# A change to a kernel

A Trainium2 kernel in raw Bass. Each change is traced through the code before it is run; then its result is given, and at the end why.

## The inputs

From the reference program:

~~~python
kernel_name = 'mk_gnn_preln_d4_gnn_r32_34ef06'
~~~

The reference program's inputs, by name, type and shape:

~~~text
x: float32 [3125, 256]
src: int32 [53125]
dst: int32 [53125]
edge_attr_4: float32 [53125, 4]
edge_attr_64: float32 [53125, 64]
L0_gnn_gamma: float32 [256]
L0_gnn_beta: float32 [256]
L0_gnn_W1: float32 [256, 256]
L0_gnn_a_src1: float32 [4, 64]
L0_gnn_a_dst1: float32 [4, 64]
L0_gnn_b1: float32 [256]
L0_gnn_W2: float32 [256, 256]
L0_gnn_a_src2: float32 [8, 32]
L0_gnn_a_dst2: float32 [8, 32]
L0_gnn_b2: float32 [256]
L0_gnn_Wu: float32 [512, 256]
L0_gnn_bu: float32 [256]
L1_gnn_mlp_w: float32 [5, 512, 256]
L1_gnn_mlp_b: float32 [5, 256]
L1_gnn_ew1: float32 [5, 1, 128]
L1_gnn_ew2: float32 [5, 3, 128]
L1_gnn_bn_g: float32 [5, 256]
L1_gnn_bn_b: float32 [5, 256]
L2_gnn_W: float32 [256, 256]
L2_gnn_b: float32 [256]
L3_gnn_W1: float32 [256, 576]
L3_gnn_b1: float32 [256]
L3_gnn_W2: float32 [256, 256]
L3_gnn_b2: float32 [256]
L3_gnn_W_ih: float32 [768, 256]
L3_gnn_b_ih: float32 [768]
L3_gnn_W_hh: float32 [768, 256]
L3_gnn_b_hh: float32 [768]
~~~

## The kernel

This version passes the check below. Parts that the changes do not touch are left out, as marked.

~~~python
from contextlib import ExitStack
import numpy as np
import concourse.bass as bass
from concourse import mybir
F32 = mybir.dt.float32
F16 = mybir.dt.float16
BF16 = mybir.dt.bfloat16
I32 = mybir.dt.int32
U32 = mybir.dt.uint32
ALU = mybir.AluOpType
ACT = mybir.ActivationFunctionType
AX = mybir.AxisListType
ET = mybir.EngineType
P = 128
# ... lines 15 to 21 left out
U = 4
GR = 128
NB = 4
S = GR * NB
# ... lines 26 to 42 left out
HW = 16
# ... lines 44 to 75 left out
        self.engine, self.semaphore, self.base, self.n = engine, semaphore, 0, 0
# ... lines 77 to 102 left out
    _, values = nc.values_load_multi_w_load_instructions(
        table[0:1, bass.ds(at, count)], engines=[engine], min_val=0, max_val=top,
        skip_runtime_bounds_check_because="the table is clamped to this range when it is made")
    return values
def program(nc, a, out):
    top = ExitStack()
    with top:
        def sb(name, shape, dt, ctx=top):
            return ctx.enter_context(nc.sbuf_tensor(name, shape, dt))
        def ps(name, shape, dt, ctx):
            return ctx.enter_context(nc.psum_tensor(name, shape, dt))
# ... lines 114 to 134 left out
        iota_bf = sb("iota_bf", [P, P], BF16)
        ident_bf = sb("ident_bf", [P, P], BF16)
# ... lines 137 to 162 left out
        mask = sb("mask", [P, 2, 2 * P], BF16, early)
# ... lines 164 to 188 left out
        with ExitStack() as ctx:
# ... lines 190 to 198 left out
            hist = ps("hist", [P, NT], F32, ctx)
# ... lines 200 to 203 left out
            with nc.Block() as block:
# ... lines 205 to 225 left out
                def _(dve):
# ... lines 227 to 230 left out
                    o.did(nc.vector.tensor_copy(iota_bf[:], iota_i[:]))
# ... lines 232 to 235 left out
                    o.did(nc.vector.tensor_scalar(ident_bf[:], iota_row[:], pidx[:, 0:1], None, ALU.is_equal))
# ... lines 237 to 242 left out
                    with dve.Fori(0, HJ // HB) as b:
                        with_slot = bass.ds(b % 2, 1)
                        dve.wait_ge(hots_used, b + 1)
                        nc.vector.tensor_tensor(
                            lo_hot[:, with_slot].rearrange("p o j n -> p (o j) n"),
                            iota_bf[0:HP].unsqueeze(1).broadcast_to([HP, HB, P]),
                            lo_f[:, bass.ds(b * HB, HB)].unsqueeze(2).broadcast_to([HP, HB, P]), ALU.is_equal)
                        nc.vector.tensor_tensor(
                            hi_hot[:, with_slot].rearrange("p o j n -> p (o j) n"),
                            iota_bf[0:HP, 0:NT].unsqueeze(1).broadcast_to([HP, HB, NT]),
# ... lines 253 to 331 left out
        with ExitStack() as ctx:
# ... lines 333 to 370 left out
            sums = ps("c_sums", [P, 512], F32, ctx)
            first_all = ps("c_first_all", [P, 512], F32, ctx)
# ... lines 373 to 377 left out
            few = ps("few", [P, 512], F32, ctx)
            turned = [ps(f"turned{i}", [P, 512], F32, ctx) for i in range(4)]
# ... lines 380 to 387 left out
            with nc.Block() as block:
# ... lines 389 to 462 left out
                def _(dve):
# ... lines 464 to 512 left out
                    o.did(nc.vector.memset(mask[:, 0, P:], 1.0))
                    o.did(nc.vector.memset(mask[:, 1, 0:P], LATE))
                    o.did(TS(mask[:, 0, 0:P], lower[:], LATE - 1.0, 1.0, ALU.mult, ALU.add))
                    o.did(TS(mask[:, 1, P:], lower[:], LATE - 1.0, 1.0, ALU.mult, ALU.add))
# ... lines 517 to 544 left out
                    for c in range(PRE):
                        if c >= 4:
                            o.need(n - 3)
                        n = o.did(nc.vector.scalar_tensor_tensor(
                            pre_same[:, c % 4, :], pre_rep[:, c // 4, c % 4 // 2 * (2 * P):(c % 4 // 2 + 1) * (2 * P)], key_raw[:, c:c + 1],
                            mask[:, c % 2, :], ALU.is_equal, ALU.mult, accum_out=number_pre[:, c:c + 1]))
# ... lines 551 to 599 left out
        with ExitStack() as ctx:
# ... lines 601 to 608 left out
            p_zT = [ps(f"p_zT{i}", [P, 2, P], F32, ctx) for i in range(2)]
            p_h = [ps(f"p_h{i}", [P, HD], F32, ctx) for i in range(2)]
            p_s = [ps(f"p_s{i}", [P, 2 * HW], F32, ctx) for i in range(2)]
            p_b = ps("p_b", [1, 1024], F32, ctx)
# ... lines 613 to 708 left out
                            take(t + 1)
                        dve.wait_ge(tabs_ps, t + 1)
                        own = acc[:, t, 0:SUMS].rearrange("p (h c) -> p h c", h=HW)
                        nc.vector.tensor_tensor(own[:, :, 0:HEAD - 1], p_h[t % 2][:].rearrange("p (h c) -> p h c", h=HW),
                                                bw_rep[:, 0:HD].rearrange("p (h c) -> p h c", h=HW), ALU.add)
                        nc.vector.tensor_tensor(own[:, :, HEAD - 1], p_s[t % 2][:, 0:HW], bw_rep[:, HD:HD + HW], ALU.add)
                        nc.vector.tensor_copy(acc[:, t, SUMS:], dinv[:, t:t + 1].broadcast_to([P, ROW - SUMS]))
                        nc.vector.tensor_tensor(tab[:, t, 0:HW], p_s[t % 2][:, HW:], bw_rep[:, HD + HW:], ALU.add).then_inc(score_out, 1)
                    nc.vector.tensor_tensor(x_sb[:], x_sb[:], h0[:], ALU.add).then_inc(x_sum, 1)
                @block.sync
                def _(sp):
                    for t in range(NT):
                        sp.wait_ge(score_out, t + 1)
                        sp.dma_start(att_dram[t * P:(t + 1) * P, :], acc[:, t, :]).then_inc(rows_out, 16)
                    sp.wait_ge(rows_out, 16 * NT)
        with_h0.close()
        end_stage()
        def rounds(engine, work):
            for k in range(4):
                work(k, k, 0)
            with engine.Fori(1, GROUPS // 4 - 1) as i:
                for k in range(4):
                    work(i * 4 + k, k, i)
            for k in range(4):
                work(GROUPS - 4 + k, k, GROUPS // 4 - 1)
        def within(j, ahead):
            return not isinstance(j, int) or j + ahead < GROUPS
        with ExitStack() as ctx:
            wu = sb("wu", [P, 4, D], F32, ctx)
            brow = sb("brow", [P, HD + D], F32, ctx)
            c_in = sem("c_in")
            with ExitStack() as inner:
                idx = [sb(f"idx{r}", [P, U], I32, inner) for r in range(4)]
                rows = [sb(f"rows{r}", [P, U, ROW], F32, inner) for r in range(4)]
                number = [sb(f"number{r}", [P, 4], F16, inner) for r in range(4)]
                place = [sb(f"place{r}", [P, 2, 2], I32, inner) for r in range(4)]
                hot = [sb(f"hot{r}", [P, U, P], F32, inner) for r in range(4)]
                away = sb("away", [P, U, P], F32, inner)
                apart = sb("apart", [P, U, P], F32, inner)
                scores = sb("scores", [P, U * HW], F32, inner)
                pen = [sb(f"pen{q}", [U * HW, P], F32, inner) for q in range(2)]
                run = sb("run", [U * HW, P], F32, inner)
                rhs = sb("rhs", [P, U, HW + 1], F32, inner)
                dl_rep = [sb(f"dl_rep{q}", [P, U, P], F32, inner) for q in range(2)]
                hotT = sb("hotT", [P, U, P], F32, inner)
                key_rep = [sb(f"key_rep{q}", [P, 4, P], F32, inner) for q in range(2)]
                same = sb("same", [P, 4, 2 * P], BF16, inner)
                place_f = sb("place_f", [P, 2, 2], F32, inner)
                zz = sb("zz", [P, U, HW], F32, inner)
                absent = sb("absent", [P, U], F32, inner)
                found = sb("found", [P, U, HW], F32, inner)
                best = sb("best", [P, HW], F32, inner)
                fall = [sb(f"fall{q}", [P, HW], F32, inner) for q in range(2)]
                scale = [sb(f"scale{q}", [P, HW], F32, inner) for q in range(2)]
                p_in = ps("p_in", [U * HW, P], F32, inner)
                p_run = ps("p_run", [P, U, HW], F32, inner)
                p_top = ps("p_top", [P, U, HW + 1], F32, inner)
                p_tab = ps("p_tab", [P, U, 2 * HW], F32, inner)
                p_out = [ps(f"p_out{q}", [P, 2, 512], F32, inner) for q in range(2)]
                rows_in = [sem(f"a_rows_in{r}") for r in range(4)]
                rep_in = [sem(f"a_rep_in{q}") for q in range(2)]
                (idx_ready, scores_ready, turned_in, run_ready, run_turned, rhs_ready, hot_ready, away_ready, tops, fall_ready, hi_ready,
                 scale_ready, hotT_ready, tab_ready, arg_ready, weight_ready, msg_ready, sums_ready, added, place_ready,
                 keys_used, apart_ready, g_order) = (sem("a_" + x) for x in (
                     "idx_ready", "scores_ready", "turned_in", "run_ready", "run_turned", "rhs_ready", "hot_ready", "away_ready", "tops",
                     "fall_ready", "hi_ready", "scale_ready", "hotT_ready", "tab_ready", "arg_ready", "weight_ready", "msg_ready",
                     "sums_ready", "added", "place_ready", "keys_used", "apart_ready", "order"))
                def heads(ap):
                    return ap.rearrange("p (h c) -> p h c", h=HW)
                def slots(r):
                    return rows[r][:, :, 0:SUMS].rearrange("p u (h c) -> p u h c", h=HW)[:, :, :, HEAD - 1]
                with nc.Block() as block:
                    @block.sync
                    def _(sp):
                        def work(g, k, i):
                            q = k % 2
                            first, n = PARTS[k]
                            if not (isinstance(g, int) and g < 2):
                                sp.wait_ge(keys_used, g - 1)
                                sp.wait_ge(hotT_ready, g - 1)
                                sp.nop().then_inc(waits_passed, 1)
                            for u in range(U):
                                sp.dma_start(pen[q][u * HW:(u + 1) * HW, :],
                                             pen_dram[bass.ds(g * (U * P) + u * P, P)].partition_broadcast(HW)).then_inc(rep_in[q], 16)
                            sp.dma_start(dl_rep[q][:], dl_dram[bass.ds(g * U, U), :].partition_broadcast(P)).then_inc(rep_in[q], 16)
                            sp.dma_start(key_rep[q][:, 0:n, :].rearrange("p u e -> p (u e)"),
                                         key_dram[bass.ds(i * (BODY * P) + (PRE + first) * P, n * P)].partition_broadcast(P)).then_inc(rep_in[q], 16)
                        rounds(sp, work)
                        sp.dma_start(wu[:], a["Wu"].rearrange("(k p) d -> p k d", k=4)).then_inc(c_in, 16)
                        for name, w in (("b1", slice(0, 256)), ("b2", slice(256, HD)), ("bu", slice(HD, HD + D))):
                            sp.dma_start(brow[:, w], a[name].partition_broadcast(P)).then_inc(c_in, 16)
                    @block.scalar
                    def _(act):
                        def indices(g, r):
                            nc.scalar.copy(idx[r][:], src_step[:, bass.ds(g * U, U)]).then_inc(idx_ready, 1)
                        def take_scores(g, r, i):
                            act.wait_ge(rows_in[r], i * 64 + 64)
                            if not (isinstance(g, int) and g == 0):
                                act.wait_ge(turned_in, g)
                            nc.scalar.copy(scores[:].rearrange("p (u h) -> p u h", u=U), slots(r)).then_inc(scores_ready, 1)
                        def edge_hot(g, r):
                            if not (isinstance(g, int) and g < 4):
                                act.wait_ge(sums_ready, g - 3)
                            if not (isinstance(g, int) and g == 0):
                                act.wait_ge(hot_ready, g)
                            for u in range(U):
                                m = nc.scalar.activation(away[:, u, :], iota_row[:], ACT.Abs, bias=column(dl_step, g * U + u), scale=-1.0)
                            m.then_inc(away_ready, 1)
                            act.wait_ge(away_ready, g + 1)
                            nc.scalar.activation(hot[r][:], away[:], ACT.Relu, bias=1.0, scale=-1.0).then_inc(hot_ready, 1)
                        def node_hot(g, q, n):
# ... lines 820 to 824 left out
                            nc.scalar.activation(hotT[:], apart[:], ACT.Relu, bias=1.0, scale=-1.0).then_inc(hotT_ready, 1)
# ... lines 826 to 848 left out
                                              ).then_inc(blank_out, 16)
                        for g in range(4):
                            indices(g, g)
                        edge_hot(0, 0)
                        edge_hot(1, 1)
                        node_hot(0, 0, 0)
                        take_scores(0, 0, 0)
                        take_scores(1, 1, 0)
                        rescale(0, 0)
                        rounds(act, work)
                    @block.gpsimd
                    def _(pool):
                        def gather(r, u):
                            nc.gpsimd.indirect_dma_start(
                                rows[r][:, u, :], None, att_dram,
                                bass.IndirectOffsetOnAxis(ap=idx[r][:, u:u + 1].bitcast(U32), axis=0)).then_inc(rows_in[r], 16)
                        def pair(r, n, before):
                            pool.wait_ge(placed, before * 16)
                            pool.nop().then_inc(waits_passed, 1)
                            for c in range(2):
                                nc.gpsimd.indirect_dma_start(
                                    count_dram, bass.IndirectOffsetOnAxis(ap=place[r][:, n, c:c + 1].bitcast(U32), axis=0),
                                    number[r][:, 2 * n + c:2 * n + c + 1], None, compute_op=ALU.add).then_inc(placed, 16)
                        def work(j, k, i):
                            ahead = within(j, 3)
                            r, before = (k + 3) % 4, i * BODY + PRE + PARTS[k][0]
                            pool.wait_ge(place_ready, j + 1)
                            if k % 2 == 0:
                                pair(k, 0, before)
                            if ahead:
                                pool.wait_ge(idx_ready, j + 4)
                                if not is_first(j):
                                    pool.wait_ge(sums_ready, j)
                                pool.nop().then_inc(waits_passed, 1)
                                gather(r, 0)
                                if k % 2 == 0:
                                    gather(r, 1)
                            if k % 2 == 0:
                                pair(k, 1, before + 2)
                            else:
                                pair(k, 0, before)
                                if ahead:
                                    gather(r, 1)
                            if ahead:
                                gather(r, 2)
                                gather(r, 3)
                        for g in range(3):
                            pool.wait_ge(idx_ready, g + 1)
                            for u in range(U):
                                gather(g, u)
                        rounds(pool, work)
                        pool.wait_ge(placed, CH * 16)
                        pool.wait_ge(blank_out, 16)
                    @block.tensor
                    def _(pe):
                        def turn(g):
                            pe.wait_ge(scores_ready, g + 1)
                            if not is_first(g):
                                pe.wait_ge(run_ready, g)
                            pe.nop().then_inc(waits_passed, 1)
                            nc.tensor.transpose(p_in[:], scores[:], ident[:]).then_inc(turned_in, 1)
                        def turn_back(g):
                            pe.wait_ge(run_ready, g + 1)
                            if not is_first(g):
                                pe.wait_ge(rhs_ready, g)
                            nc.tensor.matmul(p_run[:].rearrange("p u h -> p (u h)"), run[:], ident[0:U * HW, 0:U * HW],
                                             start=True, stop=True).then_inc(run_turned, 1)
                        def node_tops(g, r):
                            pe.wait_ge(rhs_ready, g + 1)
                            pe.wait_ge(hot_ready, g + 1)
                            if not is_first(g):
                                pe.wait_ge(hi_ready, g)
                            for u in range(U):
                                m = nc.tensor.matmul(p_top[:, u, :], hot[r][:, u, :], rhs[:, u, :], start=True, stop=True)
                            m.then_inc(tops, 1)
                        def look_up(g, tile):
                            pe.wait_ge(hotT_ready, g + 1)
                            pe.wait_ge(hi_ready, g + 1)
                            if not is_first(g):
                                pe.wait_ge(arg_ready, g)
                            for u in range(U):
                                m = nc.tensor.matmul(p_tab[:, u, :], hotT[:, u, :],
                                                     tab[:, bass.ds(tile, 1), :].rearrange("p o h -> p (o h)"), start=True, stop=True)
                            m.then_inc(tab_ready, 1)
                        def add_up(j, k, u):
                            q = k % 2
                            pe.wait_ge(msg_ready, j * U + u + 1)
                            for side in range(2):
                                m = nc.tensor.matmul(p_out[q][:, side, 0:HALF], hot[k][:, u, :], rows[k][:, u, side * HALF:(side + 1) * HALF],
                                                     start=(u == 0), stop=(u == U - 1))
                            if u == U - 1:
                                m.then_inc(sums_ready, 1)
                        def work(j, k, tiles):
                            if within(j, 1):
                                turn(j + 1)
                                turn_back(j + 1)
                                node_tops(j + 1, (k + 1) % 4)
                            if not (isinstance(j, int) and j < 2):
                                pe.wait_ge(added, j - 1)
                            for u in range(U - 1):
                                add_up(j, k, u)
                            if within(j, 1):
                                look_up(j + 1, tiles[k])
                            add_up(j, k, U - 1)
                        def body(i, last):
                            tiles = read_registers(nc, group_table, i * 4 + 1, 3 if last else 4, ET.PE, NT - 1)
                            for k in range(4):
                                work(i * 4 + k, k, tiles)
                        turn(0)
                        turn_back(0)
                        node_tops(0, 0)
                        look_up(0, read_registers(nc, group_table, 0, 1, ET.PE, NT - 1)[0])
                        body(0, False)
                        with pe.Fori(1, GROUPS // 4 - 1) as i:
                            body(i, False)
                        body(GROUPS // 4 - 1, True)
                    @block.vector
                    def _(dve):
                        o = Order(dve, g_order)
                        TT, TS, STT = nc.vector.tensor_tensor, nc.vector.tensor_scalar, nc.vector.scalar_tensor_tensor
                        lo, hi = tab[:, :, 0:HW], tab[:, :, HW:]
                        own_slots = acc[:, :, 0:SUMS].rearrange("p t (h c) -> p t h c", h=HW)[:, :, :, HEAD - 1]
                        o.link(TT(hi, own_slots, lo, ALU.add))
                        o.did(nc.vector.memset(own_slots, 1.0))
                        o.did(nc.vector.memset(acc[:, :, SUMS:], 0.0))
                        o.link(STT(hi, hi, 0.2, hi, ALU.mult, ALU.max))
                        def flat(ap):
                            return ap.rearrange("p o s -> p (o s)")
                        def over(ap, n):
                            return ap.unsqueeze(2).broadcast_to([P, HW, n])
                        def run_up(g, q, i):
                            dve.wait_ge(rep_in[q], i * 96 + 96)
                            dve.wait_ge(turned_in, g + 1)
                            nc.vector.tensor_tensor_scan(run[:], pen[q][:], p_in[:], -BIG, ALU.add, ALU.max).then_inc(run_ready, 1)
                        def run_ends(g):
                            grp = bass.ds(g * U, U)
                            dve.wait_ge(run_turned, g + 1)
                            TS(rhs[:, :, HW], last_step[:, grp], PRESENT, None, ALU.mult)
                            TT(rhs[:, :, 0:HW], p_run[:], last_step[:, grp].unsqueeze(2).broadcast_to([P, U, HW]), ALU.mult).then_inc(rhs_ready, 1)
                        def no_edge(g):
                            dve.wait_ge(tops, g + 1)
                            return TS(absent[:], p_top[:, :, HW], -PRESENT, None, ALU.add)
                        def node_max():
                            return TT(found[:], p_top[:, :, 0:HW], absent[:].unsqueeze(2).broadcast_to([P, U, HW]), ALU.add)
                        def group_max():
                            return nc.vector.tensor_reduce(best[:], found[:].rearrange("p u h -> p h u"), AX.X, ALU.max)
                        def with_own(tile):
                            return TT(best[:], best[:], flat(tab[:, bass.ds(tile, 1), 0:HW]), ALU.add)
                        def bent():
                            return STT(best[:], best[:], 0.2, best[:], ALU.mult, ALU.max)
                        def top_of(tile):
                            return TT(best[:], best[:], flat(tab[:, bass.ds(tile, 1), HW:]), ALU.max)
                        def falls(g, q, tile):
                            TT(fall[q][:], flat(tab[:, bass.ds(tile, 1), HW:]), best[:], ALU.subtract).then_inc(fall_ready, 1)
                        def new_top(g, tile):
                            dve.wait_ge(fall_ready, g + 1)
                            TT(flat(tab[:, bass.ds(tile, 1), HW:]), best[:], best[:], ALU.max).then_inc(hi_ready, 1)
                        def alike(g, k, i, n):
# ... lines 1007 to 1009 left out
                            one = STT(same[:, n, :], key_rep[k % 2][:, n // 2 * 2:n // 2 * 2 + 2, :].rearrange("p u e -> p (u e)"),
                                      column(key_raw, i * BODY + (PRE + first + n)), mask[:, n % 2, :], ALU.is_equal, ALU.mult,
# ... lines 1012 to 1135 left out
            with ExitStack() as inner:
# ... lines 1137 to 1140 left out
                p_val = [ps(f"p_val{v}", [P, 4, P], F32, inner) for v in range(2)]
                p_uni = [ps(f"p_uni{v}", [P, D], F32, inner) for v in range(2)]
# ... lines 1143 to 1147 left out
                p_fold = [ps(f"p_fold{v}", [P, 2 * D], F32, inner) for v in range(3)]
# ... lines 1149 to 1151 left out
                p_feat = ps("p_feat", [4 * NT, P], F32, inner)
# ... lines 1153 to 1156 left out
                with nc.Block() as block:
# ... lines 1158 to 1209 left out
                    def _(act):
                        act.wait_ge(feat_turned, 1)
                        nc.scalar.copy(feat[:, 0, :], p_feat[:]).then_inc(feat_high, 1)
                        act.wait_ge(feat_low, 1)
                        nc.scalar.mul(feat[:, 1, :], feat_rest[:], LO).then_inc(feat_ready, 1)
                        for t in range(NT + 2):
# ... lines 1216 to 1218 left out
                            if t >= 2:
# ... lines 1220 to 1222 left out
                                nc.scalar.copy(valT[:, (t - 2) % 5], p_val[t % 2][:]).then_inc(valT_ready, 1)
                        act.wait_ge(fold_ready, 1)
                        for m in range(2):
                            nc.scalar.copy(folded[:, m, 0:2 * D], p_fold[m][:])
                        nc.scalar.copy(folded[:, :, 2 * D:], p_fold[2][:].rearrange("p (m d) -> p m d", m=2)).then_inc(fold_taken, 1)
                        act.wait_ge(fold_ready, 2)
                        nc.scalar.copy(folded_bias[:, 0:2 * D], p_val[0][0:1].rearrange("p k d -> p (k d)"))
                        nc.scalar.copy(folded_bias[:, 2 * D:], p_val[1][0:1, 0:2].rearrange("p k d -> p (k d)")).then_inc(fold_taken, 1)
# ... lines 1231 to 1268 left out
        with ExitStack() as ctx:
# ... lines 1270 to 1276 left out
            p_hi = [ps(f"p_hi{m}", [P, W], F32, ctx) for m in range(2)]
            p_lo = [ps(f"p_lo{m}", [P, W], F32, ctx) for m in range(2)]
            p_new = [ps(f"p_new{m}", [P, W], F32, ctx) for m in range(2)]
            p_turn = [ps(f"l_p_turn{v}", [P, 2, P], F32, ctx) for v in range(2)]
# ... lines 1281 to 1380 left out
            with nc.Block() as block:
# ... lines 1382 to 1449 left out
                def _(act):
# ... lines 1451 to 1464 left out
                    with act.Fori(0, LAYERS) as l:
                        act.wait_ge(scales_ready, l + 1)
                        norm_piece(0)
                        for t in range(NT + 1):
                            if t % PT == 0 and t // PT + 2 == NT // PT:
                                edge_weights = ewT[:, bass.ds(l, 1)].rearrange("p o k c -> p (o k) c")
                                nc.scalar.copy(hT[:, :, FEAT:FEAT + 4], edge_weights)
# ... lines 1472 to 1551 left out
        with ExitStack() as ctx:
# ... lines 1553 to 1565 left out
            p_turn = [ps(f"g_p_turn{v}", [P, 2, P], F32, ctx) for v in range(2)]
            p_prod = [ps(f"g_p_prod{v}", [P, D], F32, ctx) for v in range(2)]
            p_conv = [ps(f"g_p_conv{v}", [P, 2, D], F32, ctx) for v in range(2)]
# ... lines 1569 to 1580 left out
            with nc.Block() as block:
# ... lines 1582 to 1610 left out
                def _(act):
                    apply_tiles(x_sb, hx, applied)
                    for t in range(NT + 1):
                        if t < NT:
                            act.wait_ge(hw_ready, t + 1)
                            nc.scalar.copy(hw_parts[:, t, 0, :], hx[:, t, :]).then_inc(high_ready, 1)
# ... lines 1617 to 1710 left out
        with ExitStack() as ctx:
# ... lines 1712 to 1718 left out
            with ExitStack() as inner:
                row_parts = sb("row_parts", [P, NT, 3, D], BF16, inner)
                attr_w = sb("attr_w", [P, D], F32, inner)
                with ExitStack() as inmost:
# ... lines 1723 to 1726 left out
                    p_turn = [ps(f"m_p_turn{v}", [P, 2, P], F32, inmost) for v in range(2)]
                    p_parts = [[ps(f"m_p_parts{v}{n}", [P, D], F32, inmost) for n in range(2)] for v in range(2)]
# ... lines 1729 to 1731 left out
                    with nc.Block() as block:
# ... lines 1733 to 1758 left out
                            for t in range(NT):
                                if t + 1 < NT:
                                    turn(t + 1)
                                pe.wait_ge(taken, t + 1)
                                if t >= 2:
                                    pe.wait_ge(row_ready, t - 1)
                                    pe.wait_ge(col_ready, t - 1)
                                for n in range(2):
                                    for k in range(2):
                                        r = nc.tensor.matmul(p_parts[t % 2][n][:], h3T[:, k, t * P:(t + 1) * P], node_w[:, 2 * n + k, :],
                                                             start=(k == 0), stop=(k == 1))
                                r.then_inc(products, 1)
                        @block.scalar
                        def _(act):
                            apply_tiles(x_sb, h3, applied)
                            for t in range(NT + 1):
                                if t < NT:
                                    act.wait_ge(products, t + 1)
                                    nc.scalar.copy(col_part[:, t, :], p_parts[t % 2][1][:]).then_inc(col_ready, 1)
                                    act.wait_ge(row_ready, t + 1)
                                    nc.scalar.copy(row_parts[:, t, 0, :], row_f[:, t % 4, :]).then_inc(high_ready, 1)
                                if t >= 1:
                                    act.wait_ge(rest_ready, t)
                                    nc.scalar.copy(row_parts[:, t - 1, 1, :], row_f[:, (t - 1) % 4, :]).then_inc(mid_ready, 1)
                        @block.vector
                        def _(dve):
                            def take(t):
                                dve.wait_ge(turned, t + 1)
                                nc.vector.tensor_copy(h3T[:, :, t * P:(t + 1) * P], p_turn[t % 2][:]).then_inc(taken, 1)
                            take(0)
                            dve.wait_ge(m_in, 64)
                            for t in range(NT + 2):
                                if t + 1 < NT:
                                    take(t + 1)
                                if t < NT:
                                    dve.wait_ge(products, t + 1)
                                    nc.vector.tensor_tensor(row_f[:, t % 4, :], p_parts[t % 2][0][:], m_brow[:], ALU.add).then_inc(row_ready, 1)
                                if 1 <= t <= NT:
                                    dve.wait_ge(high_ready, t)
                                    own = row_f[:, (t - 1) % 4, :]
                                    nc.vector.tensor_tensor(own, own, row_parts[:, t - 1, 0, :], ALU.subtract).then_inc(rest_ready, 1)
                                if t >= 2:
                                    dve.wait_ge(mid_ready, t - 1)
                                    nc.vector.tensor_tensor(row_parts[:, t - 2, 2, :], row_f[:, (t - 2) % 4, :], row_parts[:, t - 2, 1, :], ALU.subtract)
                group_rows = [sb(f"m_group_rows{q}", [P, U, REC], I32, inner) for q in range(4)]
                attrs = [sb(f"m_attrs{q}", [P, U, ED], F32, inner) for q in range(2)]
                ends = [rows[:, :, ED:ED + ENDS] for rows in group_rows]
                idx = [sb(f"m_idx{q}", [P, 4], I32, inner) for q in range(2)]
                col_rows = [sb(f"col_rows{q}", [P, 4, D], F32, inner) for q in range(2)]
                msg = [sb(f"m_msg{q}", [P, 4, D], F32, inner) for q in range(2)]
                turn_hot = [sb(f"turn_hot{q}", [P, 4, P], BF16, inner) for q in range(2)]
                sum_hot = [sb(f"sum_hot{q}", [P, 4, P], F32, inner) for q in range(2)]
                hotT = [sb(f"m_hotT{q}", [P, 4, P], BF16, inner) for q in range(2)]
                attrT = [sb(f"attrT{q}", [P, 2, P], F32, inner) for q in range(2)]
                local = [sb(f"m_local{q}", [P, 4], F32, inner) for q in range(2)]
                p_hotT = ps("p_hotT", [P, 4, P], BF16, inner)
                p_attrT = ps("p_attrT", [P, 2, P], F32, inner)
                p_pre = [ps(f"p_pre{q}", [P, 2, 2, D], F32, inner) for q in range(2)]
                p_sum = [ps(f"p_sum{v}", [P, 2, D], F32, inner) for v in range(2)]
                (idx_ready, turn_hot_ready, sum_hot_ready, hotT_ps, attrT_ps, turned_sb, pre_done, pre_added, msg_ready, sums_ready,
                 added, local_ready) = (sem("e_" + x) for x in (
                     "idx_ready", "turn_hot_ready", "sum_hot_ready", "hotT_ps", "attrT_ps", "turned_sb", "pre_done", "pre_added", "msg_ready",
                     "sums_ready", "added", "local_ready"))
                rows_in = [sem(f"e_rows_in{q}") for q in range(2)]
                group_in = [sem(f"e_group_in{q}") for q in range(4)]
                attrs_ready = sem("e_attrs_ready")
                def two_pairs(engine, pair_of):
                    def both(j):
                        pair_of(j * 2, 2, j)
                        pair_of(j * 2 + 1, 0, j + 1)
                    looped(engine, (GL // 2 - 1) // 2, both)
                with nc.Block() as block:
                    @block.sync
                    def _(sp):
                        def load(g, slot):
                            sp.dma_start(group_rows[slot][:], rec_dram[bass.ds(g * (U * P), U * P), :].rearrange("(p u) c -> p u c", u=U)
                                         ).then_inc(group_in[slot], 16)
                        def load_over(g, slot):
                            sp.wait_ge(idx_ready, g - 1)
                            sp.wait_ge(local_ready, g - 1)
                            sp.wait_ge(attrs_ready, g - 1)
                            sp.nop().then_inc(waits_passed, 1)
                            load(g, slot)
                        for g in range(4):
                            load(g, g)
                        with sp.Fori(1, GL // 4) as j:
                            for slot in range(4):
                                load_over(j * 4 + slot, slot)
                        for g in range(GL // 4 * 4, GL):
                            load_over(g, g % 4)
                    @block.gpsimd
                    def _(pool):
                        def gather(g, q):
                            pool.wait_ge(idx_ready, g + 3)
                            pool.wait_ge(pre_added, g + 1)
                            pool.nop().then_inc(waits_passed, 1)
                            for u in range(4):
                                nc.gpsimd.indirect_dma_start(
                                    col_rows[q][:, u, :], None, col_dram,
                                    bass.IndirectOffsetOnAxis(ap=idx[q][:, u:u + 1].bitcast(U32), axis=0)).then_inc(rows_in[q], 16)
                        def pair_of(i):
                            gather(i * 2, 0)
                            gather(i * 2 + 1, 1)
                        looped(pool, GL // 2, pair_of)
                    @block.tensor
                    def _(pe):
                        pe.nop().then_inc(attrT_ps, 2)
                        def turn(g, q, slot, n):
                            pe.wait_ge(attrs_ready, g + 3)
                            pe.wait_ge(turned_sb, g)
                            for v in range(2):
                                r = nc.tensor.transpose(p_attrT[:, v, :], attrs[q][:, 2 * v:2 * v + 2, :].rearrange("p u c -> p (u c)"), ident[:])
                            r.then_inc(attrT_ps, 1)
                            pe.wait_ge(turn_hot_ready, g + 1)
                            for u in range(4):
                                r = nc.tensor.transpose(p_hotT[:, u, :], turn_hot[q][:, u, :], ident_bf[:])
                            r.then_inc(hotT_ps, 1)
                        def products(g, q, i, tiles):
                            pe.wait_ge(turned_sb, g + 1)
                            pe.wait_ge(pre_added, g + 1)
                            for v in range(2):
                                for half in range(2):
                                    own = slice(half * ED, (half + 1) * ED)
                                    nc.tensor.matmul(p_pre[q][:, half, v, :], attrT[q][own, v, :], attr_w[own, :],
                                                     start=(v == 0), stop=False, skip_group_check=True)
                            for u in range(4):
                                for n in range(3):
                                    r = nc.tensor.matmul(p_pre[q][:, u % 2, u // 2, :], hotT[q][:, u, :],
                                                         row_parts[:, bass.ds(tiles[u], 1), n, :].rearrange("p o d -> p (o d)"),
                                                         start=False, stop=(u >= 2 and n == 2), skip_group_check=True)
                            r.then_inc(pre_done, 1)
                        def add_up(g, q):
                            pe.wait_ge(msg_ready, g + 1)
                            pe.wait_ge(sum_hot_ready, g + 1)
                            for v in range(2):
                                pe.wait_ge(added, g * 4 + 2 * v + 2)
                                for u in range(2):
                                    r = nc.tensor.matmul(p_sum[v][:, u, :], sum_hot[q][:, 2 * v + u, :], msg[q][:, 2 * v + u, :], start=True, stop=True)
                                r.then_inc(sums_ready, 1)
                        def pair_of(i, slot, n):
                            tiles = read_registers(nc, by_src_table, i * 8 + 4, 8, ET.PE, NT - 1)
                            products(i * 2 + 1, 1, i, tiles[0:4])
                            turn(i * 2 + 2, 0, slot, n)
                            add_up(i * 2, 0)
                            products(i * 2 + 2, 0, i + 1, tiles[4:8])
                            turn(i * 2 + 3, 1, slot + 1, n)
                            add_up(i * 2 + 1, 1)
                        turn(0, 0, 0, 0)
                        products(0, 0, 0, read_registers(nc, by_src_table, 0, 4, ET.PE, NT - 1))
                        turn(1, 1, 1, 0)
                        two_pairs(pe, pair_of)
                        products(GL - 1, 1, GL // 2 - 1, read_registers(nc, by_src_table, SL - 4, 4, ET.PE, NT - 1))
                        add_up(GL - 2, 0)
                        add_up(GL - 1, 1)
                    @block.scalar
                    def _(act):
                        act.nop().then_inc(idx_ready, 2)
                        act.nop().then_inc(attrs_ready, 2)
                        def pack(g, q, slot, n):
                            act.wait_ge(group_in[slot], n * 16 + 16)
                            if not (isinstance(g, int) and g < 2):
                                act.wait_ge(attrT_ps, g + 1)
                            nc.scalar.copy(attrs[q][:], group_rows[slot][:, :, 0:ED].bitcast(F32)).then_inc(attrs_ready, 1)
                        def prepare(g, q, i, slot, n):
                            act.wait_ge(group_in[slot], n * 16 + 16)
                            if i is not None:
                                act.wait_ge(rows_in[q], i * 64)
                            nc.scalar.copy(idx[q][:], ends[slot][:, :, 0:1].rearrange("p u o -> p (u o)")).then_inc(idx_ready, 1)
                            act.wait_ge(attrT_ps, g + 3)
                            if i is not None:
                                act.wait_ge(pre_done, g - 1)
                            nc.scalar.copy(attrT[q][:], p_attrT[:])
                            act.wait_ge(hotT_ps, g + 1)
                            nc.scalar.copy(hotT[q][:], p_hotT[:]).then_inc(turned_sb, 1)
                        def finish(g, q):
                            act.wait_ge(pre_added, g + 3)
                            nc.scalar.activation(msg[q][:], msg[q][:], ACT.Relu).then_inc(msg_ready, 1)
                        def widen_hot(g, q):
                            act.wait_ge(turn_hot_ready, g + 1)
                            if not (isinstance(g, int) and g < 2):
                                act.wait_ge(sums_ready, g * 2 - 2)
                            nc.scalar.copy(sum_hot[q][:], turn_hot[q][:]).then_inc(sum_hot_ready, 1)
                        def pair_of(i, slot, n):
                            finish(i * 2, 0)
                            pack(i * 2 + 2, 0, slot, n)
                            widen_hot(i * 2 + 1, 1)
                            prepare(i * 2 + 2, 0, i + 1, slot, n)
                            finish(i * 2 + 1, 1)
                            pack(i * 2 + 3, 1, slot + 1, n)
                            widen_hot(i * 2 + 2, 0)
                            prepare(i * 2 + 3, 1, i + 1, slot + 1, n)
                        pack(0, 0, 0, 0)
                        pack(1, 1, 1, 0)
                        prepare(0, 0, None, 0, 0)
                        widen_hot(0, 0)
                        prepare(1, 1, None, 1, 0)
                        two_pairs(act, pair_of)
                        finish(GL - 2, 0)
                        widen_hot(GL - 1, 1)
                        finish(GL - 1, 1)
                    @block.vector
                    def _(dve):
                        TT, TS = nc.vector.tensor_tensor, nc.vector.tensor_scalar
                        dve.nop().then_inc(pre_added, 2)
                        dve.nop().then_inc(added, 4)
                        dve.nop().then_inc(local_ready, 2)
                        def choose(g, q, i, slot, n):
                            dve.wait_ge(group_in[slot], n * 16 + 16)
                            if i is not None:
                                dve.wait_ge(sum_hot_ready, g - 1)
                            TT(local[q][:], ends[slot][:, :, 1:2].rearrange("p u o -> p (u o)"), by_src_first[:, bass.ds(g * 4, 4)], ALU.subtract).then_inc(local_ready, 1)
                            dve.wait_ge(local_ready, g + 3)
                            if i is not None:
                                dve.wait_ge(hotT_ps, g - 1)
                            for u in range(4):
                                r = TS(turn_hot[q][:, u, :], iota_bf[:], local[q][:, u:u + 1], None, ALU.is_equal)
                            r.then_inc(turn_hot_ready, 1)
                        def banked(ap):
                            return ap[:].rearrange("p (v h) d -> p h v d", h=2)
                        def sum_parts(g, q, i):
                            dve.wait_ge(rows_in[q], i * 64 + 64)
                            dve.wait_ge(pre_done, g + 1)
                            if not is_first(g):
                                dve.wait_ge(sums_ready, g * 2 - 2)
                            for half in range(2):
                                r = TT(banked(msg[q])[:, half], banked(col_rows[q])[:, half], p_pre[q][:, half], ALU.add)
                            r.then_inc(pre_added, 1)
                        def add_sums(g, q, tiles):
                            for u in range(4):
# ... lines 1988 to 2019 left out
            p_t = [ps(f"u_p_t{q}", [P, 2, P], F32, ctx) for q in range(2)]
            p_rz = [ps(f"u_p_rz{q}", [P, 2 * D], F32, ctx) for q in range(2)]
            p_n = [ps(f"u_p_n{q}", [P, 2 * D], F32, ctx) for q in range(2)]
# ... lines 2023 to 2034 left out
            with nc.Block() as block:
# ... lines 2036 to 2082 left out
                def _(act):
                    act.nop().then_inc(gates_ps, 1)
                    act.nop().then_inc(copies, 1)
                    def take_state(t, q):
                        nc.scalar.copy(hslot[q][:], h3T[:, :, bass.ds(t * P, P)]).then_inc(slot_ready, 1)
                    def take_sums(t, q):
                        act.wait_ge(turns, t + 1)
                        nc.scalar.copy(aggT[q][:], p_t[q][:]).then_inc(copies, 1)
# ... lines 2091 to 2175 left out
~~~

## The check

Each version is built for the chip and then run in the instruction-level simulator with its race detector on. The run must end, and the outputs must be finite and agree with the reference within bounds. A version can fail by a data race, a semaphore race, a deadlock, NaN or inf, wrong values, a read of memory that it has not written, or a refusal by the build. The simulator fills memory that was never written with NaN and refuses most reads of bytes that still belong to an earlier tile.

## Change 1, to the kernel above

~~~diff
--- before.py
+++ after.py
@@ -760,7 +760,8 @@
                 best = sb("best", [P, HW], F32, inner)
                 fall = [sb(f"fall{q}", [P, HW], F32, inner) for q in range(2)]
                 scale = [sb(f"scale{q}", [P, HW], F32, inner) for q in range(2)]
-                p_in = ps("p_in", [U * HW, P], F32, inner)
+                p_scores = ps("p_scores", [P, 4 * P], F32, inner)
+                p_in, p_spare = p_scores[0:U * HW, 0:P], p_scores[:, P:]
                 p_run = ps("p_run", [P, U, HW], F32, inner)
                 p_top = ps("p_top", [P, U, HW + 1], F32, inner)
                 p_tab = ps("p_tab", [P, U, 2 * HW], F32, inner)
@@ -901,6 +902,9 @@
                         pool.wait_ge(blank_out, 16)
                     @block.tensor
                     def _(pe):
+                        def keep_clock(n):
+                            for _ in range(n):
+                                nc.tensor.matmul(p_spare, ident_bf[:], mask[:].rearrange("p a b -> p (a b)")[:, 0:3 * P], start=True, stop=True)
                         def turn(g):
                             pe.wait_ge(scores_ready, g + 1)
                             if not is_first(g):
@@ -941,15 +945,20 @@
                         def work(j, k, tiles):
                             if within(j, 1):
                                 turn(j + 1)
+                                keep_clock(2)
                                 turn_back(j + 1)
+                                keep_clock(2)
                                 node_tops(j + 1, (k + 1) % 4)
                             if not (isinstance(j, int) and j < 2):
                                 pe.wait_ge(added, j - 1)
                             for u in range(U - 1):
+                                keep_clock(2)
                                 add_up(j, k, u)
                             if within(j, 1):
                                 look_up(j + 1, tiles[k])
+                            keep_clock(2)
                             add_up(j, k, U - 1)
+                            keep_clock(2)
                         def body(i, last):
                             tiles = read_registers(nc, group_table, i * 4 + 1, 3 if last else 4, ET.PE, NT - 1)
                             for k in range(4):
~~~

### Trace

1. The diff, hunk by hunk.
 - Hunk 1: `p_in` stops being its own `[U * HW, P]` PSUM tensor. `p_scores` is `[P, 4 * P]` F32, 512 × 4 = 2048 bytes per partition. `p_in` is its partitions 0-63, columns 0-127; `p_spare` is partitions 0-127, columns 128-511.
 - Hunk 2: `keep_clock(n)` issues n matmuls into `p_spare`, stationary `ident_bf`, moving 384 columns of `mask`, with no wait and no increment.
 - Hunk 3: `work` calls `keep_clock(2)` after `turn`, after `turn_back`, before each early `add_up`, after `look_up`, and after the last `add_up`.

2. Does PSUM still fit? With whole banks per tensor: `p_scores` 1, `p_run` 1, `p_top` 1, `p_tab` 1, `p_out` two tensors of 4096 bytes = 4. The sum is 8 banks of 8. The old `p_in`, rounded to a bank, was also 1, so the total does not grow.

3. Are the matmul operands legal? `ident_bf[:]` is [128,128] BF16. `mask` is [128,2,256] BF16, flattened to 512 columns, sliced to 384. The output is [128,384] F32, 1536 bytes starting at byte 512, and ends at byte 2048. That is one bank, N = 384 ≤ 512, both inputs 16-bit. It closes.

4. Who wrote those inputs? `ident_bf` comes from `TS`-style `o.did(nc.vector.tensor_scalar(ident_bf[:], ...))` in the first block. `mask[:, 0, P:]`, `mask[:, 1, 0:P]`, `mask[:, 0, 0:P]` and `mask[:, 1, P:]` are all written in the second block. Columns 0-383 of the flat view are covered. `mask` lives in `early`, and `alike` in this same block still reads `mask[:, n % 2, :]`, so it is allocated here. PE and DVE both only read it in the printed lines. Closed.

5. Can the new `start=True` spoil an accumulation? The Trainium skill's PSUM page says it clears the written bits of the whole bank over the quadrants written. The other user of this bank is the transpose into `p_in`, one shot, with nothing added to it; data in columns 0-127 stays. The `p_out` groups open around `keep_clock` are in other banks. No wrong value arises this way.

6. Who reads the bank while PE writes it? `turn(g)` ends with `nc.tensor.transpose(p_in[:], ...).then_inc(turned_in, 1)`. `run_up(g)` on DVE does `dve.wait_ge(turned_in, g + 1)`, then `tensor_tensor_scan(run[:], pen[q][:], p_in[:], ...)`, then increments `run_ready`.
 - First trip, j = 0: `turn(1)` brings `turned_in` to 2. DVE is released to scan p_in partitions 0-63. PE's next instructions are the two `keep_clock` matmuls, which carry no wait on `run_ready`. They write partitions 0-127 of the same bank. The first PE wait on the scan is `pe.wait_ge(run_ready, g + 1)` = 2 inside `turn_back(1)`, after both matmuls.
 - Middle trip, j = 9: `turned_in` = 11 releases the scan of group 10; the two matmuls precede the wait for `run_ready` ≥ 11.
 - Last trip with `within(j, 1)`, j = GROUPS - 2: the same order with `turn(GROUPS - 1)`.

7. Does column disjointness save it? The bytes differ, 0-511 against 512-2047, but the PSUM page says a TensorE write and a VectorE read on one bank and quadrant at once collide even at disjoint columns, raising an error and mostly giving the reader wrong data. Quadrants 0 and 1 are shared. Could another semaphore order the pair? `scores_ready` and `run_ready, g` in `turn` precede the scan of the new group, and `rep_in[q]` only delays DVE. Nothing orders scan and matmuls either way.

8. The other placements. After `turn_back(j + 1)`, `run_ready` ≥ j + 2 shows the scan finished. The calls among the `add_up`s and the final pair come later in PE order, and the next `turn` has not yet written `p_in`, so DVE has no p_in read pending. ACT writes `scores` and does not touch `p_in`. These close by `pe.wait_ge(run_ready, g + 1)`.

9. `p_spare` writes follow each other on PE alone, whose matmuls complete in program order, and nobody reads them. No semaphore count changes, so neither a deadlock nor a semaphore race follows.

10. Weighing: values, space and operands close. The remaining fault is the unordered bank access of step 6, repeated for every group after the first. The matmuls come directly behind the transpose that releases the scan. The forecast is a PSUM bank conflict reported by the race detector between the first `keep_clock(2)` and the scan of `p_in`.

Verdict before the run: it fails with a data race (chance of passing: 8 in 100).

### Result

The version failed with a data race.

~~~text
PsumBankConflict: PSUM bank conflict (core 0): DVE READ(p_scores) and the earlier PE WRITE(p_scores) both use PSUM bank 0, partitions 0-31, and nothing orders them: the earlier instruction is PE instruction #636 and engine DVE is only synchronized with PE instructions through #634.
Prior Instruction I-2880 :  PE Matmult out=[dt.float32@p_scores_set+128:[[512, 128], [1, 384]]] in=[dt.bfloat16@mask_set:[[512, 128], [1, 384]], dt.bfloat16@ident_bf_set:[[128, 128], [1, 128]]] start_tensor_calc=True stop_tensor_calc=True tile_size=(128, 128) tile_position=(0, 0) 
Current Instruction I-3638 : DVE TensorScalarPtr wait:S[a_turned_in]>=2 out=[dt.float32@run_set:[[128, 64], [1, 128]]] in=[dt.float32@pen1_set:[[128, 64], [1, 128]], -1000000000000000000000000000000, dt.float32@p_scores_set:[[512, 64], [1, 128]]] op0=AluOpType.add reverse0=False op1=AluOpType.max reverse1=False apply_transpose=False is_tensor_scalar_addr=False is_scalar_tensor_tensor=True is_tensor_tensor_scan=True negate_second_output=False  update:S[a_run_ready]++1
~~~

## Trying a fix

Step 6 found this fault. PE #636, a matmul into `p_scores_set+128`, follows the transpose that `S[a_turned_in]>=2` releases. The DVE scan into `run_set` is synchronized only through PE #634. The two `keep_clock` matmuls must leave the span between `turn(j + 1)` and the `run_ready` wait.

~~~diff
--- before.py
+++ after.py
@@ -945,6 +945,6 @@
                         def work(j, k, tiles):
                             if within(j, 1):
+                                keep_clock(2)
                                 turn(j + 1)
-                                keep_clock(2)
                                 turn_back(j + 1)
                                 keep_clock(2)
~~~

Before `turn(j + 1)`, the earlier `turn_back(j)` has waited for `run_ready` ≥ j + 1, so the scan of group j is over. The moved matmuls then precede the transpose whose `turned_in` increment releases the next scan. Every other `keep_clock` follows `turn_back` and precedes the next `turn`. No count or bank total changes. The remaining risk is the final pair, which has no increment and relies on the block's end to order it before PSUM is reused. Chance of passing: 90 in 100.

The patched version passed the check.

The passing run confirms that moving the first pair ahead of `turn(j + 1)` cures the fault without an added wait; it was not run on a chip. The move gives up matmuls during the scan. In the try, `S[a_turned_in]>=2` does not release the transpose: the transpose's increment satisfies that wait, and the wait then releases the scan. "must leave the span" is too strong: a filler in `p_run`'s bank could stay, since `node_tops(j, ...)` waited for `rhs_ready` ≥ j + 1. The order behind the final, uncounted pair rests on the block's end.

## Why change 1 failed

The deciding rule is the Trainium skill's, on its PSUM page: a TensorE write and a VectorE read on one bank and quadrant must be ordered even when their columns are disjoint. Before the change, PE's next write to this bank came only after a wait on `run_ready`. A chip would be harmed when the two overlap: the run ends with status 1004 and the reader mostly gets wrong data.

The trace in hindsight. The cause was reached. Steps 6 and 7 decided it and hold: the first finds no wait between the release of the scan and the fillers, the second rules out disjoint columns as protection.

The first result settles that the build accepts the operands and the space. Step 4's claim that PE and DVE only read `mask` holds for the printed lines of this block only; printed lines of an earlier block have DVE write it. The patched version passed with step 8's other placements unchanged, which supports the argument from `run_ready` there.

To carry over. When filler matmuls are put into spare columns of a PSUM bank, check every other engine's access to that bank and quadrant: each must either be finished, by a wait PE has already passed or a barrier such as the block's end, before the filler issues, or be held by a wait for the completion of the filler, of a later PE matmul or of an explicit PE drain, or by such a barrier.
